# A change to a kernel

A Trainium2 kernel in raw Bass. Each change is traced through the code before it is run; then its result is given, and at the end why.

## The inputs

From the reference program:

~~~python
kernel_name = 'mk_hybrid_d2_jaxref_r8_10b596'
~~~

The reference program's inputs, by name, type and shape:

~~~text
L0_attn_a_x: float32 [1, 2048, 128]
L0_attn_a_W_in: float32 [3072, 128]
L0_attn_a_b_in: float32 [3072]
L0_attn_a_W_out: float32 [128, 1024]
L0_attn_a_b_out: float32 [128]
L0_attn_b_qkv_w: float32 [384, 128]
L0_attn_b_qkv_b: float32 [384]
L0_attn_b_kn_g: float32 [8]
L0_attn_b_kn_b: float32 [8]
L0_attn_b_vn_g: float32 [8]
L0_attn_b_vn_b: float32 [8]
L0_attn_b_temperature: float32 [16, 1, 1]
L0_attn_b_attn_bias: float32 [16, 8, 8]
L0_attn_b_p1_w: float32 [128, 128]
L0_attn_b_p1_b: float32 [128]
L0_attn_b_p2_w: float32 [128, 128]
L0_attn_b_p2_b: float32 [128]
L0_ffn_gate_w1: float32 [128, 128]
L0_ffn_gate_b1: float32 [128]
L0_ffn_gate_w2: float32 [8, 128]
L0_ffn_gate_b2: float32 [8]
L0_ffn_W1: float32 [512, 128]
L0_ffn_b1: float32 [512]
L0_ffn_W2: float32 [128, 512]
L0_ffn_b2: float32 [128]
L0_ffn_TW1: float32 [8, 512, 128]
L0_ffn_Tb1: float32 [8, 512]
L0_ffn_TW2: float32 [8, 128, 512]
L0_ffn_Tb2: float32 [8, 128]
L1_attn_a_Wq: float32 [128, 128]
L1_attn_a_bq: float32 [128]
L1_attn_a_Wk: float32 [128, 128]
L1_attn_a_bk: float32 [128]
L1_attn_a_Wv: float32 [128, 128]
L1_attn_a_bv: float32 [128]
L1_attn_a_Wo: float32 [128, 128]
L1_attn_a_bo: float32 [128]
L1_attn_b_ln_g: float32 [128]
L1_attn_b_ln_b: float32 [128]
L1_attn_b_qkv_w: float32 [384, 128]
L1_attn_b_qkv_b: float32 [384]
L1_attn_b_gate_w: float32 [128, 128]
L1_attn_b_gate_b: float32 [128]
L1_attn_b_proj_w: float32 [128, 128]
L1_attn_b_proj_b: float32 [128]
L1_ffn_W_r: float32 [128, 128]
L1_ffn_W_k: float32 [128, 128]
L1_ffn_W_v: float32 [128, 128]
L1_ffn_mu_r: float32 [128]
L1_ffn_mu_k: float32 [128]
~~~

## The kernel

This version passes the check below. Parts that the changes do not touch are left out, as marked.

~~~python
from contextlib import ExitStack
import numpy as np
import concourse.bass as bass
from concourse import mybir
ALU = mybir.AluOpType
ACT = mybir.ActivationFunctionType
AX_X = mybir.AxisListType.X
F32 = mybir.dt.float32
F32R = mybir.dt.float32r
BF16 = mybir.dt.bfloat16
P = 128
T = 2048
CW = 512
NC = T // CW
NT = T // P
EPS = 1e-5
HEADS = 16
class Scope:
    def __init__(self, nc, stack, prefix):
        self.nc, self.stack, self.prefix = nc, stack, prefix
    def sb(self, name, shape, dt=F32):
        return self.stack.enter_context(self.nc.sbuf_tensor(f"{self.prefix}_{name}", shape, dt))
    def ps(self, name, shape, dt=F32):
        return self.stack.enter_context(self.nc.psum_tensor(f"{self.prefix}_{name}", shape, dt))
    def sem(self, name):
        return self.stack.enter_context(self.nc.semaphore(f"{self.prefix}_{name}"))
def chunk(c):
    return slice(c * CW, (c + 1) * CW)
def tile(t):
    return slice(t * P, (t + 1) * P)
class Norm:
    def __init__(self, scope):
        self.mean, self.centred, self.squared, self.var, self.std, self.diag, self.spread, self.out, self.recip = (
            scope.sem(n) for n in ("mean", "centred", "squared", "var", "std", "diag", "spread", "out", "recip"))
        self.runs = 0
def layernorm(nc, norm, const, x, out):
    b = NC * norm.runs
    norm.runs += 1
    with ExitStack() as stack:
# ... lines 40 to 47 left out
        with nc.Block(no_gpsimd_drain=True) as block:
            @block.tensor
            def _(pe):
                def variances(c):
                    pe.wait_ge(norm.squared, b + c + 1)
                    for j in range(4):
                        last = nc.tensor.matmul(var[:, c, j:j + 1], sq[:, tile(4 * c + j)], const["mean"][:, 0:1],
                                                start=True, stop=True)
                    last.then_inc(norm.var, 1)
                def spread_out(c):
                    pe.wait_ge(norm.diag, b + c + 1)
                    nc.tensor.matmul(spread[:, c], const["ones"][:], diag[:, c].rearrange("p j q -> p (j q)"),
                                     start=True, stop=True).then_inc(norm.spread, 1)
                for c in range(NC):
                    nc.tensor.matmul(spread[:, c], const["mean"][:], x[:, chunk(c)],
# ... lines 63 to 69 left out
            def _(act):
# ... lines 71 to 73 left out
                def root(c):
                    act.wait_ge(norm.var, b + c + 1)
                    nc.scalar.activation(std[:, c], var[:, c, 0:4], ACT.Sqrt, bias=const["eps"][:]).then_inc(norm.std, 1)
# ... lines 77 to 82 left out
            def _(dve):
                def diagonal(c):
# ... lines 85 to 87 left out
                    nc.vector.tensor_tensor(diag[:, c], const["ident"][:, None, :].broadcast_to([P, 4, P]),
                                            rstd[:, c, :, None].broadcast_to([P, 4, P]),
# ... lines 90 to 98 left out
                                            ALU.subtract).then_inc(norm.centred, 1)
                diagonal(0)
                for c in range(1, NC):
                    diagonal(c)
                    scale(c - 1)
                scale(NC - 1)
KD = 64
PAIRS = HEADS * KD // P
MAX_W = 2 * CW
SLOTS = 3
# ... lines 109 to 165 stand in the diff
        wo = s.sb("out_weights", [P, P])
        bias = s.sb("bias", [P, 4])
        vbias = s.sb("value_bias", [P, P])
        cos, sin = trig[:, 0], trig[:, 1]
        obias = s.sb("out_bias", [P, 1])
        t1 = s.sb("turned", [P, 2, CW])
        t2 = s.sb("straight", [P, 2, CW])
        y = s.sb("rotated", [P, 2, CW])
        q_hi = [s.sb(f"q_hi{h}", [P, T], F32R) for h in range(2)]
        q_lo = [s.sb(f"q_lo{h}", [KD + 1, T], F32R) for h in range(2)]
        k_st = [s.sb(f"k_stack{h}", [P, T], F32R) for h in range(2)]
        k_one = [s.sb(f"k_one{h}", [KD + 1, T], F32R) for h in range(2)]
        v = s.sb("values", [P, NT, P])
        part = s.sb("part_max", [P, NC, 2, 4, 2])
        mx = s.sb("maxima", [P, NC, 2, 4])
        rows = s.sb("max_rows", [8, 2, P], F32R)
        probs = s.sb("probs", [P, PROBS, 2, CW])
        acc_p = s.sb("den_even", [P, 2, 2, CW])
        acc_d = s.sb("den_odd", [P, 2, 2, CW])
        zero = s.sb("zero", [P, 2])
        log_den = s.sb("log_den", [P, CW])
        rden = s.sb("rden", [P, CW])
        yv = s.sb("attended", [P, 2, CW])
        slot = s.ps("slot", [P, SLOTS, 2, CW])
        acc_y = s.ps("acc_y", [P, 2, CW])
        loaded = s.sem("weights_loaded")
        out_loaded = s.sem("out_weights_and_bias_loaded")
        filled = s.sem("slots_filled")
        dve_read = s.sem("slots_read_dve")
        act_read = s.sem("slots_read_act")
        turned = s.sem("rope_turned")
# ... lines 197 to 203 stand in the diff
        pool_added = s.sem("added_even")
        dve_added = s.sem("added_odd")
        rden_done = s.sem("rden_done")
        y_done = s.sem("attended_done")
# ... lines 208 to 260 stand in the diff
                        elif kind == "v":
                            c = p[2]
                            for j in range(4):
                                last = nc.tensor.matmul(sl[:, 0, tile(j)], n[:, tile(4 * c + j)],
# ... lines 265 to 273 stand in the diff
                                k0 = g * MAX_W + b * CW
                                diagonal = k0 + m == (qt + 1) * P
# ... lines 276 to 292 stand in the diff
                            diagonal = kt >= 4 * c
                            for h in range(2):
                                nc.tensor.matmul(sl[:, h, a:], k_st[h][:, tile(kt)], q_hi[h][:, q0:q0 + m],
                                                 start=True, stop=False)
# ... lines 297 to 326 stand in the diff
                                last = nc.tensor.matmul(o, const["ones"][:, 0:KD], acc_d[:, c % 2, h],
                                                        start=False, stop=True)
# ... lines 329 to 349 stand in the diff
                                    outs = (q_hi[h][0:KD, chunk(c)], q_hi[h][KD:P, chunk(c)])
                                else:
                                    outs = (k_st[h][hi_rows[h], chunk(c)], k_one[h][0:KD, chunk(c)])
                                for o in outs:
# ... lines 354 to 431 stand in the diff
                                else:
# ... lines 433 to 498 stand in the diff
                        elif kind == "max":
# ... lines 500 to 519 stand in the diff
TERMS = [(0, 0), (0, 1), (1, 0), (0, 2), (2, 0), (1, 1)]
KROWS = len(TERMS) * HD
PAIRS_H = HEADS // 2
QUADS = HEADS // 4
INVERT_AFTER = 3
GROUPS = NT * NC
DVE_HEADS = 8
def head_at(pos):
    return pos // 4 + 4 * (pos % 4)
def project_narrow(nc, n, wq, wk, wv, bq, bk, bv, v, q_stack, scratch):
    with ExitStack() as stack:
# ... lines 531 to 533 left out
        parts = s.sb("parts", [P, 2, PARTS, T], BF16)
# ... lines 535 to 537 left out
        hi_done = s.sem("hi_done")
        rest_done = s.sem("rest_done")
        mid_done = s.sem("mid_done")
        lo_done = s.sem("lo_done")
        v_read = s.sem("v_read_q_stack_cleared")
        stored = s.sem("parts_stored")
        items = [(w, c) for c in range(NC) for w in range(2)]
        with nc.Block(no_gpsimd_drain=True) as block:
            @block.tensor
            def _(pe):
                for i, (w, c) in enumerate(items):
                    nc.tensor.matmul(acc[:, i], (wq, wk)[w], n[:, chunk(c)], start=True,
                                     stop=True).then_inc(projected, 1)
                for g in range(4):
                    pe.wait_ge(full_done, g + 1)
                    for j in range(4):
                        last = nc.tensor.matmul(acc[:, g, tile(j)], n[:, tile(4 * g + j)], wv, start=True, stop=True)
                    last.then_inc(projected, 1)
            @block.vector
            def _(dve):
                for i, (w, c) in enumerate(items):
# ... lines 559 to 561 left out
                for i, (w, c) in enumerate(items):
                    dve.wait_ge(full_done, i + 1)
                    dve.wait_ge(hi_done, i + 1)
                    nc.vector.tensor_tensor(rest[:, w, chunk(c)], full[:, w, chunk(c)], parts[:, w, 0, chunk(c)],
                                            ALU.subtract).then_inc(rest_done, 1)
                for i, (w, c) in enumerate(items):
                    dve.wait_ge(rest_done, i + 1)
                    dve.wait_ge(mid_done, i + 1)
                    nc.vector.tensor_tensor(parts[:, w, 2, chunk(c)], rest[:, w, chunk(c)], parts[:, w, 1, chunk(c)],
                                            ALU.subtract).then_inc(lo_done, 1)
                for g in range(4):
                    dve.wait_ge(projected, 8 + g + 1)
                    nc.vector.tensor_tensor(v[:, 4 * g:4 * g + 4], acc[:, g].rearrange("p (t e) -> p t e", t=4),
                                            bv[:, None, :].broadcast_to([P, 4, P]), ALU.add).then_inc(v_read, 1)
            @block.scalar
            def _(act):
                for i, (w, c) in enumerate(items):
                    act.wait_ge(full_done, i + 1)
                    nc.scalar.activation(parts[:, w, 0, chunk(c)], full[:, w, chunk(c)], ACT.Copy).then_inc(hi_done, 1)
                for i, (w, c) in enumerate(items):
                    act.wait_ge(rest_done, i + 1)
                    nc.scalar.activation(parts[:, w, 1, chunk(c)], rest[:, w, chunk(c)], ACT.Copy).then_inc(mid_done, 1)
# ... lines 584 to 588 left out
            def _(sp):
                sp.wait_ge(hi_done, len(items))
                for w in range(2):
                    sp.dma_start(scratch[w, 0], parts[:, w, 0]).then_inc(stored, 16)
                sp.wait_ge(mid_done, len(items))
                for w in range(2):
                    sp.dma_start(scratch[w, 1], parts[:, w, 1]).then_inc(stored, 16)
                sp.wait_ge(lo_done, len(items))
                for w in range(2):
                    sp.dma_start(scratch[w, 2], parts[:, w, 2]).then_inc(stored, 16)
                sp.wait_ge(stored, 2 * PARTS * 16)
def stack_parts(nc, q_stack, scratch, k_scratch):
    with ExitStack() as stack:
# ... lines 602 to 605 left out
        with nc.Block(no_gpsimd_drain=True) as block:
            def load(eng, w, dst):
                for t, term in enumerate(TERMS):
                    src = scratch[w, term[w]].rearrange("(pair par d) x -> par d pair x", par=2, d=HD)
                    for par in range(2):
                        r = 64 * par + HD * t
                        eng.dma_start(dst[r:r + HD], src[par]).then_inc(stacked, 16)
# ... lines 613 to 622 left out
def softmax_over_heads(nc, const, x, q_stack, v, k_scratch, w_out, b_out):
    scale = float(1.0 / np.sqrt(np.float32(HD)))
    with ExitStack() as stack:
# ... lines 626 to 629 left out
        mx = s.sb("maxima", [P, 2, CW], BF16)
# ... lines 631 to 633 left out
        slot = s.ps("slot", [P, 2, 2, CW])
# ... lines 635 to 637 left out
        cleared = s.sem("v_and_k_cleared")
        filled = s.sem("slots_filled")
# ... lines 640 to 669 left out
        with nc.Block(no_gpsimd_drain=True) as block:
            @block.sync
            def _(sp):
                def load(kt, buf):
                    for par in range(2):
                        sp.dma_start(kt_stack[64 * par:64 * par + KROWS, buf].rearrange("r (pair two) k -> r pair two k", two=2)
                                     [:, :, par], k_scratch[par][:, :, bass.ts(kt, P)])\
                            .then_inc(k_loaded[buf], 16)
                sp.wait_ge(cleared, 2)
                load(0, 0)
                load(1, 1)
                with sp.Fori(0, NT // 2 - 1) as i:
                    for b in range(2):
                        last_step = 8 * i + 4 * b + 3
                        sp.wait_ge(filled, SL * (exp_pass(last_step) + 1))
# ... lines 685 to 687 left out
            def _(pool):
                nc.gpsimd.memset(v_pad[:], 0.0).then_inc(cleared, 1)
                pool.wait_ge(cleared, 2)
# ... lines 691 to 812 left out
                def maxima(g, b, first_read):
                    dve.wait_ge(read, first_read)
                    r = rounded[:, b]
                    for k, m in enumerate((8, 4, 2, 1)):
                        if k:
                            dve.wait_ge(tree, 4 * g + k)
                        elif not (isinstance(g, int) and g < 2):
                            dve.wait_ge(filled, SL * (exp_pass(g - 2) + 1))
                        o = r[:, 0:m] if m > 1 else mx[:, b:b + 1]
                        nc.vector.tensor_tensor(o, r[:, 0:m], r[:, m:2 * m], ALU.max).then_inc(tree, 1)
# ... lines 823 to 875 left out
        added = s.sem("x_added")
# ... lines 877 to 957 left out
        old = s.sb("before", [P, 2, T])
# ... lines 959 to 971 left out
        value = s.sem("value_products")
        multiplied = s.sem("multiplied")
        added = s.sem("x_added")
# ... lines 975 to 1041 left out
        step = s.sem("norm_steps")
# ... lines 1043 to 1053 left out
        added = s.sem("x_added")
# ... lines 1055 to 1179 left out
        items = [(m, c) for c in range(NC) for m in range(2)]
# ... lines 1181 to 1255 left out
        cleared = s.sem("cleared")
# ... lines 1257 to 1259 left out
        turned = s.sem("k_turned")
# ... lines 1261 to 1269 left out
        added = s.sem("x_added")
# ... lines 1271 to 1395 left out
    def __init__(self, nc, scope, dram, names, label):
        self.nc, self.dram, self.names = nc, dram, names
        self.sem = scope.sem(f"{label}_loaded")
        self.tiles = {k: scope.sb(f"w_{k}", list(dram[k].shape), dram[k].dtype) for k in names}
# ... lines 1400 to 1516 left out
    for pos in range(HEADS):
# ... lines 1518 to 1535 left out
    rows = lambda r: np.broadcast_to(r, (P,) + r.shape)
# ... lines 1537 to 1580 left out
def kernel(**inputs):
# ... lines 1582 to 1585 left out
    dram = {k: nc.dram_tensor(f"in_{k}", v.shape, mybir.dt.from_np(v.dtype), kind="ExternalInput").ap()
# ... lines 1587 to 1591 left out
~~~

## The check

Each version is built for the chip and then run in the instruction-level simulator with its race detector on. The run must end, and the outputs must be finite and agree with the reference within bounds. A version can fail by a data race, a semaphore race, a deadlock, NaN or inf, wrong values, a read of memory that it has not written, or a refusal by the build. The simulator fills memory that was never written with NaN and refuses most reads of bytes that still belong to an earlier tile.

## Change 1, to the kernel above

~~~diff
--- before.py
+++ after.py
@@ -109,57 +109,101 @@
 PROBS = 4
 LAG = 2
 PAIR_COLS = 6 * P
-def pair_schedule():
-    def needs(c):
-        return ([("rope", "dve", 0, c), ("rope", "dve", 1, c), ("hi", None, 0, c), ("v", "dve", c), ("hi", None, 1, c),
-                 ("lo", None, 0, c), ("lo", None, 1, c)] +
-                [("max", "dve", h, qt, g) for qt in range(4 * c, 4 * c + 4) for h in range(2)
-                 for g in range(qt // 8 + 1)])
-    plan = needs(0) + [("turn", "act", 0)]
-    late = []
+def pair_schedule(following):
+    ahead = {}
+    def place(c, kts, items):
+        for k, item in enumerate(items):
+            ahead.setdefault((c, kts[k * len(kts) // len(items)]), []).append(item)
+    place(0, range(0, 4), prepare(2))
+    place(1, range(0, 6), maxima(2))
+    place(1, [6], [TURN[2]])
+    place(2, range(0, 4), prepare(3))
+    place(2, range(4, 10), maxima(3))
+    place(2, [10], [TURN[3]])
+    if following:
+        place(3, range(6, 9), prepare(0))
+        place(3, range(9, 12), maxima(0))
+        place(3, range(11, 14), prepare(1))
+        place(3, [14], [TURN[0]])
+    plan = []
     for c in range(NC):
         keys = 4 * c + 4
-        ahead = (needs(c + 1) if c + 1 < NC else [])
-        emitted = 0
         for kt in range(keys):
             plan.append(("score", "act", c, kt))
-            late.append([LAG, ("value", None, c, kt)])
-            if kt == keys - 1:
-                late.append([LAG + 2, ("den", "act", c)])
-                late.append([LAG + 5, ("out", "dve", c)])
-            for item in late:
-                item[0] -= 1
-            plan += [item[1] for item in late if item[0] < 0]
-            late = [item for item in late if item[0] >= 0]
-            due = (kt + 1) * len(ahead) // keys
-            if c == 0 or kt < keys - 1:
-                plan += ahead[emitted:due]
-                emitted = due
-        plan += ahead[emitted:]
-        if c + 1 < NC:
-            plan.append(("turn", "act", c + 1))
-    plan += [item[1] for item in sorted(late, key=lambda item: item[0])]
-    return plan
+            if kt >= LAG:
+                plan.append(("value", None, c, kt - LAG))
+            elif c:
+                plan.append(("value", None, c - 1, 4 * c + kt - LAG))
+            if c and kt == DEN_STEP:
+                plan.append(("den", "act", c - 1))
+            if c and kt == OUT_STEP:
+                plan.append(("out", "dve", c - 1))
+            plan += ahead.get((c, kt), [])
+    last = maxima(1) if following else []
+    for item in [("value", None, NC - 1, NT - 2), ("value", None, NC - 1, NT - 1), ("den", "act", NC - 1),
+                 ("out", "dve", NC - 1)]:
+        plan += last[:2]
+        last = last[2:]
+        plan.append(item)
+    return plan + ([TURN[1]] if following else [])
+def prepare(c):
+    return [("rope", "dve", 1, c), ("rope", "dve", 0, c), ("hi", None, 1, c), ("lo", None, 1, c), ("hi", None, 0, c),
+            ("v", "dve", c), ("lo", None, 0, c)]
+def maxima(c):
+    return [("max", "dve", h, qt, g) for qt in range(4 * c, 4 * c + 4) for h in range(2) for g in range(qt // 8 + 1)]
+DEN_STEP = LAG
+OUT_STEP = LAG + 1
+TURN = [("turn", "act", c) for c in range(NC)]
+def added_to(c, kt):
+    return (c, kt + 2) if c and kt < 2 else (c, kt)
+def last_maximum(c):
+    return maxima(c)[-1]
+INCREMENTS = {
+    "filled": lambda p: 1 if p[1] else 0,
+    "dve_read": lambda p: 1 if p[1] == "dve" else 0,
+    "act_read": lambda p: 1 if p[1] == "act" else 0,
+    "rotated": lambda p: 1 if p[0] == "rope" else 0,
+    "hi_done": lambda p: 4 if p[0] == "hi" else 0,
+    "lo_done": lambda p: 2 if p[0] == "lo" else 0,
+    "max_done": lambda p: 1 if p[0] == "max" and p == last_maximum(p[3] // 4) else 0,
+    "row_loaded": lambda p: 32 if p[0] == "turn" else 0,
+    "value_done": lambda p: 1 if p[0] == "value" else 0,
+    "pool_added": lambda p: 1 if p[0] == "value" and p[3] % 2 == 0 and added_to(*p[2:]) == p[2:] else 0,
+    "dve_added": lambda p: 1 if p[0] == "value" and p[3] % 2 == 1 and added_to(*p[2:]) == p[2:] else 0,
+    "cleared": lambda p: 1 if p[0] == "value" and p[2:] == (0, 1) else 0,
+    "rden_done": lambda p: 1 if p[0] == "den" else 0,
+    "y_done": lambda p: 1 if p[0] == "den" else 0,
+}
+class Section:
+    def __init__(self, plan, start, turn=None, i=0):
+        self.plan, self.start, self.turn, self.i = plan, start, turn, i
+        self.fills = [p for p in plan if p[1]]
+        self.scores = [p for p in plan if p[0] == "score"]
+    def within(self, i):
+        return Section(self.plan, self.start, self.turn, i)
+    def before(self, sem):
+        return self.start[sem] + (self.i * self.turn[sem] if self.turn else 0)
+    def after(self, sem, step, pos=None):
+        at = self.plan.index(step) if step in self.plan else None
+        if at is None or (pos is not None and at >= pos):
+            return self.before(sem)
+        return self.before(sem) + sum(INCREMENTS[sem](p) for p in self.plan[:at + 1])
 def attention_a(nc, const, x, n, w_pairs, bias_pairs, value_bias, out_bias, trig):
-    plan = pair_schedule()
-    fills = [p for p in plan if p[1]]
-    fill_no = {p: i for i, p in enumerate(fills)}
-    dve_slots = {p: i for i, p in enumerate([p for p in fills if p[1] == "dve"])}
-    act_slots = {p: i for i, p in enumerate([p for p in fills if p[1] == "act"])}
-    scores = [p for p in plan if p[0] == "score"]
-    step_no = {p[2:]: i for i, p in enumerate(scores)}
-    NF, ND, NA, NS = len(fills), len(dve_slots), len(act_slots), len(scores)
-    def width(c, kt):
-        return CW - first(c, kt)
+    first_plan = prepare(0) + prepare(1) + maxima(0) + [TURN[0]] + maxima(1) + [TURN[1]]
+    loop_plan = pair_schedule(True)
+    last_plan = pair_schedule(False)
+    per_turn = {sem: sum(inc(p) for p in loop_plan) for sem, inc in INCREMENTS.items()}
+    at_loop = {sem: sum(inc(p) for p in first_plan) for sem, inc in INCREMENTS.items()}
+    lead = Section(first_plan, {sem: 0 for sem in INCREMENTS})
+    body = Section(loop_plan, at_loop, per_turn)
+    tail = Section(last_plan, {sem: at_loop[sem] + (PAIRS - 1) * per_turn[sem] for sem in INCREMENTS})
+    def run(eng, section_of):
+        section_of(lead)
+        with eng.Fori(0, PAIRS - 1) as i:
+            section_of(body.within(i))
+        section_of(tail)
     def first(c, kt):
         return max(0, kt - 4 * c) * P
-    pool_adds = [k for k in step_no if k[1] % 2 == 0 and (k[1] > 0 or k[0] == 0)]
-    dve_adds = [k for k in step_no if k[1] % 2 == 1 and (k[1] > 1 or k[0] == 0)]
-    added_no = {k: i for adds in (pool_adds, dve_adds) for i, k in enumerate(adds)}
-    for c in range(1, NC):
-        added_no[(c, 0)], added_no[(c, 1)] = added_no[(c, 2)], added_no[(c, 3)]
-    NPA, NDA = len(pool_adds), len(dve_adds)
-    last_needed = max(dve_slots[("rope", "dve", 1, NC - 1)], dve_slots[("v", "dve", NC - 1)]) + 1
     with ExitStack() as stack:
         s = Scope(nc, stack, "aa")
         w = s.sb("weights", [P, 5 * P])
@@ -197,7 +241,6 @@
         rotated = s.sem("rope_rotated")
         hi_done = s.sem("hi_written")
         lo_done = s.sem("lo_written")
-        part_done = s.sem("part_max_done")
         max_done = s.sem("max_done")
         row_loaded = s.sem("max_rows_loaded")
         value_done = s.sem("value_products")
@@ -208,53 +251,61 @@
         prepared = s.sem("ones_and_zeros_prepared")
         cleared = s.sem("den_odd_cleared")
         x_biased = s.sem("x_biased")
-        HI_PER_CHUNK = 8
         hi_rows = {0: slice(0, KD), 1: slice(KD, P)}
+        def slot_of(sec, p):
+            return slot[:, sec.fills.index(p) % SLOTS]
+        def probs_of(sec, c, kt):
+            return probs[:, sec.scores.index(("score", "act", c, kt)) % PROBS]
         with nc.Block(no_gpsimd_drain=True) as block:
             @block.sync
             def _(sp):
-                sp.dma_start(obias[:], out_bias).then_inc(out_loaded, 16)
                 def load(i):
                     sp.dma_start(w[:], w_pairs[:, bass.ts(i, PAIR_COLS)][:, 0:5 * P]).then_inc(loaded, 16)
                     sp.dma_start(bias[:], bias_pairs[:, bass.ts(i, 4)]).then_inc(loaded, 16)
                     sp.dma_start(vbias[:], value_bias[:, bass.ts(i, P)]).then_inc(loaded, 16)
                 def load_out(i):
                     sp.dma_start(wo[:], w_pairs[:, bass.ts(i, PAIR_COLS)][:, 5 * P:]).then_inc(out_loaded, 16)
-                def max_rows(i, c):
-                    sp.wait_ge(act_read, i * NA + act_slots[("turn", "act", c)] + 1)
-                    for h in range(2):
-                        dst = q_lo[h][KD:KD + 1, chunk(c)].rearrange("o (j q) -> o j q", j=4)
-                        sp.dma_start(dst.bitcast(F32), rows[4 * h:4 * h + 4, c % 2, :].bitcast(F32)).then_inc(row_loaded, 16)
                 load(0)
+                sp.dma_start(obias[:], out_bias).then_inc(out_loaded, 16)
                 load_out(0)
-                with sp.Fori(0, PAIRS - 1) as i:
-                    for c in range(NC - 1):
-                        max_rows(i, c)
-                    sp.wait_ge(dve_read, i * ND + last_needed)
-                    load(i + 1)
-                    max_rows(i, NC - 1)
-                    sp.wait_ge(filled, i * NF + fill_no[("out", "dve", NC - 1)] + 1)
-                    load_out(i + 1)
-                for c in range(NC):
-                    max_rows(PAIRS - 1, c)
+                def section(sec):
+                    for p in sec.plan:
+                        if p[0] == "turn":
+                            c = p[2]
+                            sp.wait_ge(act_read, sec.after("act_read", p))
+                            for h in range(2):
+                                dst = q_lo[h][KD:KD + 1, chunk(c)].rearrange("o (j q) -> o j q", j=4)
+                                sp.dma_start(dst.bitcast(F32), rows[4 * h:4 * h + 4, c % 2, :].bitcast(F32))\
+                                    .then_inc(row_loaded, 16)
+                        elif p == ("v", "dve", NC - 1) and sec.turn:
+                            sp.wait_ge(dve_read, sec.after("dve_read", p))
+                            load(sec.i + 1)
+                        elif p == ("out", "dve", NC - 1) and sec.turn:
+                            sp.wait_ge(filled, sec.after("filled", p))
+                            load_out(sec.i + 1)
+                run(sp, section)
             @block.tensor
             def _(pe):
                 pe.wait_ge(prepared, 3)
-                with pe.Fori(0, PAIRS) as i:
-                    pe.wait_ge(loaded, (i + 1) * 48)
-                    for p in plan:
+                def section(sec):
+                    if sec is not lead:
+                        pe.wait_ge(dve_read, sec.before("dve_read"))
+                        pe.wait_ge(act_read, sec.before("act_read"))
+                    for pos, p in enumerate(sec.plan):
                         kind = p[0]
                         if p[1]:
-                            no = fill_no[p]
+                            no = sec.fills.index(p)
                             if no >= SLOTS:
-                                before = fills[no - SLOTS]
-                                if before[1] == "dve":
-                                    pe.wait_ge(dve_read, i * ND + dve_slots[before] + 1)
+                                old = sec.fills[no - SLOTS]
+                                if old[1] == "dve":
+                                    pe.wait_ge(dve_read, sec.after("dve_read", old))
                                 else:
-                                    pe.wait_ge(act_read, i * NA + act_slots[before] + 1)
-                            sl = slot[:, no % SLOTS]
+                                    pe.wait_ge(act_read, sec.after("act_read", old))
+                            sl = slot_of(sec, p)
                         if kind == "rope":
                             _, _, which, c = p
+                            if c == 0 and which == 1:
+                                pe.wait_ge(loaded, 48 if sec is lead else (sec.i + 2) * 48)
                             for b in range(2):
                                 last = nc.tensor.matmul(sl[:, b], w[:, tile(2 * which + b)], n[:, chunk(c)],
                                                         start=True, stop=True)
@@ -265,9 +316,9 @@
                                                         w[:, tile(4)], start=True, stop=True)
                         elif kind == "max":
                             _, _, h, qt, g = p
-                            if h == 0 and g == 0 and qt % 4 == 0:
-                                pe.wait_ge(hi_done, i * NC * HI_PER_CHUNK + (qt // 4 + 1) * HI_PER_CHUNK)
-                                pe.wait_ge(lo_done, i * NC * 4 + (qt // 4 + 1) * 4)
+                            if p == maxima(qt // 4)[0]:
+                                pe.wait_ge(hi_done, sec.after("hi_done", ("hi", None, 0, qt // 4), pos))
+                                pe.wait_ge(lo_done, sec.after("lo_done", ("lo", None, 0, qt // 4), pos))
                             keys = min(MAX_W, (qt + 1) * P - g * MAX_W)
                             for b in range((keys + CW - 1) // CW):
                                 m = min(CW, keys - b * CW)
@@ -276,17 +327,17 @@
                                 last = nc.tensor.matmul(sl[:, b, 0:m], q_hi[h][:, tile(qt)], k_st[h][:, k0:k0 + m],
                                                         start=True, stop=not diagonal)
                                 if diagonal:
-                                    last = nc.tensor.matmul(sl[:, b, m - P:m], const["ident_bf"][:], const["mask_q"][:],
-                                                            start=False, stop=True)
+                                    last = nc.tensor.matmul(sl[:, b, m - P:m], const["ident_bf"][:],
+                                                            const["mask_q"][:], start=False, stop=True)
                         elif kind == "turn":
                             c = p[2]
-                            pe.wait_ge(max_done, i * NC + c + 1)
+                            pe.wait_ge(max_done, sec.after("max_done", last_maximum(c), pos))
                             last = nc.tensor.transpose(sl[0:8, 0, 0:P], mx[:, c].rearrange("p h j -> p (h j)"),
                                                        const["ident"][:])
                         elif kind == "score":
                             _, _, c, kt = p
                             if kt == 0:
-                                pe.wait_ge(row_loaded, i * NC * 32 + (c + 1) * 32)
+                                pe.wait_ge(row_loaded, sec.after("row_loaded", TURN[c], pos))
                             a = first(c, kt)
                             q0 = c * CW + a
                             m = CW - a
@@ -297,30 +348,27 @@
                                 last = nc.tensor.matmul(sl[:, h, a:], k_one[h][:, tile(kt)], q_lo[h][:, q0:q0 + m],
                                                         start=False, stop=not diagonal)
                                 if diagonal:
-                                    last = nc.tensor.matmul(sl[:, h, a:a + P], const["ident_bf"][:], const["mask_k"][:],
-                                                            start=False, stop=True)
+                                    last = nc.tensor.matmul(sl[:, h, a:a + P], const["ident_bf"][:],
+                                                            const["mask_k"][:], start=False, stop=True)
                         elif kind == "value":
                             _, _, c, kt = p
-                            step = step_no[(c, kt)]
-                            pe.wait_ge(act_read, i * NA + act_slots[("score", "act", c, kt)] + 1)
-                            if kt == 0 and c < 2:
-                                pe.wait_ge(y_done, i * NC)
-                            elif kt == 0:
-                                pe.wait_ge(y_done, i * NC + c - 1)
+                            pe.wait_ge(act_read, sec.after("act_read", ("score", "act", c, kt)))
+                            if kt == 0:
+                                pe.wait_ge(y_done, sec.after("y_done", ("den", "act", (c - 2) % NC), pos))
                             if kt == 4 * c:
-                                pe.wait_ge(dve_read, i * ND + dve_slots[("v", "dve", c)] + 1)
+                                pe.wait_ge(dve_read, sec.after("dve_read", ("v", "dve", c), pos))
                             a = first(c, kt)
                             for h in range(2):
-                                last = nc.tensor.matmul(acc_y[KD * h:KD * h + KD, c % 2, a:], v[:, kt, KD * h:KD * h + KD],
-                                                        probs[:, step % PROBS, h, a:],
+                                last = nc.tensor.matmul(acc_y[KD * h:KD * h + KD, c % 2, a:],
+                                                        v[:, kt, KD * h:KD * h + KD], probs_of(sec, c, kt)[:, h, a:],
                                                         start=(kt == 0), stop=(kt == 4 * c + 3))
                             last.then_inc(value_done, 1)
                         elif kind == "den":
                             c = p[2]
-                            pe.wait_ge(pool_added, i * NPA + added_no[(c, 4 * c + 2)] + 1)
-                            pe.wait_ge(dve_added, i * NDA + added_no[(c, 4 * c + 3)] + 1)
+                            pe.wait_ge(pool_added, sec.after("pool_added", ("value", None, c, 4 * c + 2)))
+                            pe.wait_ge(dve_added, sec.after("dve_added", ("value", None, c, 4 * c + 3)))
                             if c == 0:
-                                pe.wait_ge(cleared, i + 1)
+                                pe.wait_ge(cleared, sec.after("cleared", ("value", None, 0, 1)))
                             for h in range(2):
                                 o = sl[KD * h:KD * h + KD, 0]
                                 nc.tensor.matmul(o, const["ones"][:, 0:KD], acc_p[:, c % 2, h], start=True, stop=False)
@@ -329,21 +377,20 @@
                         elif kind == "out":
                             c = p[2]
                             if c == 0:
-                                pe.wait_ge(out_loaded, 16 + (i + 1) * 16)
-                            pe.wait_ge(y_done, i * NC + c + 1)
+                                pe.wait_ge(out_loaded, 16 + ((sec.i if sec.turn else PAIRS - 1) + 1) * 16)
+                            pe.wait_ge(y_done, sec.after("y_done", ("den", "act", c)))
                             last = nc.tensor.matmul(sl[:, 0], wo[:], yv[:, c % 2], start=True, stop=True)
                         if p[1]:
                             last.then_inc(filled, 1)
-                    pe.wait_ge(dve_read, (i + 1) * ND)
-                    pe.wait_ge(act_read, (i + 1) * NA)
+                run(pe, section)
             @block.scalar
             def _(act):
                 nc.scalar.preload_act_table_set("natural_log_exp_and_others")
-                with act.Fori(0, PAIRS) as i:
-                    for p in plan:
+                def section(sec):
+                    for pos, p in enumerate(sec.plan):
                         if p[0] == "hi":
                             _, _, which, c = p
-                            act.wait_ge(rotated, i * NC * 2 + 2 * c + which + 1)
+                            act.wait_ge(rotated, sec.after("rotated", ("rope", "dve", which, c)))
                             for h in range(2):
                                 src = y[KD * h:KD * h + KD, which]
                                 if which == 0:
@@ -354,78 +401,67 @@
                                     nc.scalar.activation(o, src, ACT.Copy).then_inc(hi_done, 1)
                         if p[1] != "act":
                             continue
-                        act.wait_ge(filled, i * NF + fill_no[p] + 1)
-                        sl = slot[:, fill_no[p] % SLOTS]
+                        sl = slot_of(sec, p)
                         if p[0] == "turn":
                             c = p[2]
-                            if c >= 2:
-                                act.wait_ge(row_loaded, i * NC * 32 + (c - 1) * 32)
-                            else:
-                                act.wait_ge(row_loaded, i * NC * 32)
+                            act.wait_ge(filled, sec.after("filled", p))
+                            if sec is not lead:
+                                act.wait_ge(row_loaded, sec.after("row_loaded", TURN[(c - 2) % NC], pos))
                             nc.scalar.activation(rows[:, c % 2], sl[0:8, 0, 0:P], ACT.Copy,
                                                  scale=-1.0).then_inc(act_read, 1)
                         elif p[0] == "den":
-                            c = p[2]
+                            act.wait_ge(filled, sec.after("filled", p))
                             nc.scalar.activation(log_den[:], sl[:, 0], ACT.Ln).then_inc(act_read, 1)
-                            act.wait_ge(act_read, i * NA + act_slots[p] + 1)
-                            act.wait_ge(y_done, i * NC + c)
+                            act.wait_ge(act_read, sec.after("act_read", p))
+                            act.wait_ge(y_done, sec.after("y_done", ("den", "act", (p[2] - 1) % NC), pos))
                             nc.scalar.activation(rden[:], log_den[:], ACT.Exp, scale=-1.0).then_inc(rden_done, 1)
                         else:
                             _, _, c, kt = p
-                            step = step_no[(c, kt)]
-                            old = scores[step - PROBS][2:] if step >= PROBS else None
-                            if old:
-                                act.wait_ge(value_done, i * NS + step - PROBS + 1)
-                                old_add = old if old in pool_adds or old in dve_adds else (old[0], old[1] + 2)
-                                if old[1] % 2 == 0:
-                                    act.wait_ge(pool_added, i * NPA + added_no[old_add] + 1)
-                                else:
-                                    act.wait_ge(dve_added, i * NDA + added_no[old_add] + 1)
-                            elif step == 0:
-                                act.wait_ge(value_done, i * NS)
-                                act.wait_ge(pool_added, i * NPA)
-                                act.wait_ge(dve_added, i * NDA)
+                            act.wait_ge(filled, sec.after("filled", p))
+                            no = sec.scores.index(p)
+                            old = sec.scores[(no - PROBS) % len(sec.scores)][2:]
+                            act.wait_ge(value_done, sec.after("value_done", ("value", None) + old, pos))
+                            if no < PROBS or old[1] % 2 == 0:
+                                act.wait_ge(pool_added, sec.after("pool_added", ("value", None) + added_to(*old), pos))
+                            if no < PROBS or old[1] % 2 == 1:
+                                act.wait_ge(dve_added, sec.after("dve_added", ("value", None) + added_to(*old), pos))
                             a = first(c, kt)
-                            nc.scalar.activation(probs[:, step % PROBS, :, a:], sl[:, :, a:], ACT.Exp,
+                            nc.scalar.activation(probs_of(sec, c, kt)[:, :, a:], sl[:, :, a:], ACT.Exp,
                                                  scale=1.0 / 8.0).then_inc(act_read, 1)
+                run(act, section)
             @block.gpsimd
             def _(pool):
                 nc.gpsimd.memset(zero[:], 0.0).then_inc(prepared, 1)
                 pool.wait_ge(prepared, 3)
-                def add(i, c, kt, los):
-                    k = added_no[(c, kt)]
-                    pool.wait_ge(lo_done, i * NC * 4 + los)
-                    pool.wait_ge(act_read, i * NA + act_slots[("score", "act", c, kt)] + 1)
-                    if k:
-                        pool.wait_ge(pool_added, i * NPA + k)
-                    a = first(c, kt)
-                    src = probs[:, step_no[(c, kt)] % PROBS, :, a:]
-                    dst = acc_p[:, c % 2, :, a:]
-                    if kt == 2 and c >= 2:
-                        pool.wait_ge(filled, i * NF + fill_no[("den", "act", c - 2)] + 1)
-                    elif k == 0:
-                        pool.wait_ge(filled, i * NF)
-                    if kt == 0:
-                        nc.gpsimd.tensor_tensor(dst, src, zero[:, :, None].broadcast_to([P, 2, CW]),
-                                                ALU.add).then_inc(pool_added, 1)
-                    elif kt == 2 and c >= 1:
-                        nc.gpsimd.tensor_tensor(dst, probs[:, step_no[(c, 0)] % PROBS], src,
-                                                ALU.add).then_inc(pool_added, 1)
-                    else:
-                        nc.gpsimd.tensor_tensor(dst, dst, src, ALU.add).then_inc(pool_added, 1)
-                with pool.Fori(0, PAIRS) as i:
-                    los = adds = 0
-                    for p in plan:
-                        if p[0] == "value" and p[2:] in pool_adds:
-                            add(i, *p[2:], los)
-                            adds += 1
+                def section(sec):
+                    adds, subtractions = sec.before("pool_added"), sec.before("lo_done")
+                    for pos, p in enumerate(sec.plan):
+                        if INCREMENTS["pool_added"](p):
+                            _, _, c, kt = p
+                            pool.wait_ge(pool_added, adds)
+                            pool.wait_ge(lo_done, subtractions)
+                            adds = sec.after("pool_added", p)
+                            pool.wait_ge(act_read, sec.after("act_read", ("score", "act", c, kt)))
+                            a = first(c, kt)
+                            src = probs_of(sec, c, kt)[:, :, a:]
+                            dst = acc_p[:, c % 2, :, a:]
+                            if kt == 0 or (c and kt == 2):
+                                pool.wait_ge(filled, sec.after("filled", ("den", "act", (c - 2) % NC), pos))
+                            if kt == 0:
+                                nc.gpsimd.tensor_tensor(dst, src, zero[:, :, None].broadcast_to([P, 2, CW]),
+                                                        ALU.add).then_inc(pool_added, 1)
+                            elif c and kt == 2:
+                                nc.gpsimd.tensor_tensor(dst, probs_of(sec, c, 0), src,
+                                                        ALU.add).then_inc(pool_added, 1)
+                            else:
+                                nc.gpsimd.tensor_tensor(dst, dst, src, ALU.add).then_inc(pool_added, 1)
                         elif p[0] == "lo":
                             _, _, which, c = p
-                            pool.wait_ge(pool_added, i * NPA + adds)
+                            pool.wait_ge(pool_added, adds)
                             for h in range(2):
-                                pool.wait_ge(lo_done, i * NC * 4 + los)
-                                los += 1
-                                pool.wait_ge(hi_done, i * NC * 8 + c * 8 + 4 * which + 2 * h + 2)
+                                pool.wait_ge(lo_done, subtractions)
+                                subtractions = sec.after("lo_done", p) - 1 + h
+                                pool.wait_ge(hi_done, sec.after("hi_done", ("hi", None, which, c)))
                                 if which == 0:
                                     r = slice(KD * h, KD * h + KD)
                                     src_hi, o = q_hi[h][r, chunk(c)], q_lo[h][0:KD, chunk(c)]
@@ -433,66 +469,60 @@
                                     src_hi, o = k_st[h][hi_rows[h], chunk(c)], k_st[h][hi_rows[1 - h], chunk(c)]
                                 nc.gpsimd.tensor_tensor(o, y[KD * h:KD * h + KD, which], src_hi.bitcast(F32),
                                                         ALU.subtract).then_inc(lo_done, 1)
+                run(pool, section)
             @block.vector
             def _(dve):
                 for h in range(2):
                     nc.vector.memset(k_one[h][KD:KD + 1, :].bitcast(F32), 1.0).then_inc(prepared, 1)
                 dve.wait_ge(out_loaded, 32)
-                with dve.Fori(0, PAIRS) as i:
-                    dve.wait_ge(loaded, (i + 1) * 48)
-                    def add(c, kt):
-                        if kt == 1 and c > 0:
-                            return
-                        dve.wait_ge(act_read, i * NA + act_slots[("score", "act", c, kt)] + 1)
-                        k = added_no[(c, kt)]
-                        dve.wait_ge(dve_added, i * NDA + k)
+                def section(sec):
+                    def add(p, pos):
+                        _, _, c, kt = p
+                        dve.wait_ge(act_read, sec.after("act_read", ("score", "act", c, kt)))
+                        dve.wait_ge(dve_added, sec.after("dve_added", p) - 1)
                         a = first(c, kt)
-                        src = probs[:, step_no[(c, kt)] % PROBS, :, a:]
+                        src = probs_of(sec, c, kt)[:, :, a:]
                         dst = acc_d[:, c % 2, :, a:]
                         if kt == 1:
                             nc.vector.memset(acc_d[:, c % 2, :, 0:a], 0.0).then_inc(cleared, 1)
                             nc.vector.tensor_copy(dst, src).then_inc(dve_added, 1)
-                        elif kt == 3 and c > 0:
-                            if c >= 2:
-                                dve.wait_ge(filled, i * NF + fill_no[("den", "act", c - 2)] + 1)
-                            nc.vector.tensor_tensor(dst, probs[:, step_no[(c, 1)] % PROBS], src,
-                                                    ALU.add).then_inc(dve_added, 1)
+                        elif kt == 3 and c:
+                            dve.wait_ge(filled, sec.after("filled", ("den", "act", (c - 2) % NC), pos))
+                            nc.vector.tensor_tensor(dst, probs_of(sec, c, 1), src, ALU.add).then_inc(dve_added, 1)
                         else:
                             nc.vector.tensor_tensor(dst, dst, src, ALU.add).then_inc(dve_added, 1)
-                    parts = 0
-                    for p in plan:
+                    for pos, p in enumerate(sec.plan):
                         kind = p[0]
-                        if kind == "value":
-                            if p[3] % 2 == 1:
-                                add(p[2], p[3])
-                            continue
+                        if INCREMENTS["dve_added"](p):
+                            add(p, pos)
                         if kind == "den":
                             c = p[2]
-                            dve.wait_ge(rden_done, i * NC + c + 1)
-                            dve.wait_ge(value_done, i * NS + step_no[(c, 4 * c + 3)] + 1)
+                            dve.wait_ge(rden_done, sec.after("rden_done", p))
+                            dve.wait_ge(value_done, sec.after("value_done", ("value", None, c, 4 * c + 3)))
                             nc.vector.tensor_tensor(yv[:, c % 2], acc_y[:, c % 2], rden[:],
                                                     ALU.mult).then_inc(y_done, 1)
                         if p[1] != "dve":
                             continue
-                        no = fill_no[p]
-                        sl = slot[:, no % SLOTS]
-                        dve.wait_ge(filled, i * NF + no + 1)
+                        sl = slot_of(sec, p)
                         if kind == "rope":
                             _, _, which, c = p
-                            k = i * NC * 2 + 2 * c + which
+                            if c == 0 and which == 1:
+                                dve.wait_ge(loaded, 48 if sec is lead else (sec.i + 2) * 48)
+                            dve.wait_ge(filled, sec.after("filled", p))
                             nc.vector.scalar_tensor_tensor(t1[:, which], sl[:, 1], bias[:, 2 * which + 1:2 * which + 2],
                                                            cos[:, chunk(c)], ALU.add, ALU.mult).then_inc(turned, 1)
                             nc.vector.scalar_tensor_tensor(t2[:, which], sl[:, 0], bias[:, 2 * which:2 * which + 1],
                                                            sin[:, chunk(c)], ALU.add, ALU.mult).then_inc(dve_read, 1)
-                            dve.wait_ge(turned, k + 1)
-                            dve.wait_ge(dve_read, i * ND + dve_slots[p] + 1)
-                            if c:
-                                dve.wait_ge(hi_done, i * NC * 8 + (c - 1) * 8 + 4 * which + 4)
-                                dve.wait_ge(lo_done, i * NC * 4 + (c - 1) * 4 + 2 * which + 2)
+                            dve.wait_ge(turned, sec.after("rotated", p))
+                            dve.wait_ge(dve_read, sec.after("dve_read", p))
+                            if not (sec is lead and c == 0):
+                                dve.wait_ge(hi_done, sec.after("hi_done", ("hi", None, which, (c - 1) % NC), pos))
+                                dve.wait_ge(lo_done, sec.after("lo_done", ("lo", None, which, (c - 1) % NC), pos))
                             nc.vector.tensor_tensor(y[:, which], t1[:, which], t2[:, which],
                                                     ALU.add).then_inc(rotated, 1)
                         elif kind == "v":
                             c = p[2]
+                            dve.wait_ge(filled, sec.after("filled", p))
                             nc.vector.tensor_tensor(v[:, 4 * c:4 * c + 4], sl[:, 0].rearrange("p (t e) -> p t e", e=P),
                                                     vbias[:, None, :].broadcast_to([P, 4, P]),
                                                     ALU.add).then_inc(dve_read, 1)
@@ -500,20 +530,23 @@
                             _, _, h, qt, g = p
                             c, j = qt // 4, qt % 4
                             keys = min(MAX_W, (qt + 1) * P - g * MAX_W)
+                            dve.wait_ge(filled, sec.after("filled", p))
                             o = part[:, c, h, j, g:g + 1] if c >= 2 else mx[:, c, h, j:j + 1]
                             nc.vector.tensor_reduce(o, sl.rearrange("p b m -> p (b m)")[:, 0:keys], AX_X,
                                                     ALU.max).then_inc(dve_read, 1)
-                            if qt % 4 == 3 and h == 1 and g == qt // 8:
-                                dve.wait_ge(dve_read, i * ND + dve_slots[p] + 1)
+                            if p == last_maximum(c):
+                                dve.wait_ge(dve_read, sec.after("dve_read", p))
                                 if c >= 2:
                                     nc.vector.tensor_reduce(mx[:, c], part[:, c], AX_X, ALU.max).then_inc(max_done, 1)
                                 else:
                                     dve.sem_inc(max_done, 1)
                         elif kind == "out":
                             c = p[2]
+                            dve.wait_ge(filled, sec.after("filled", p))
                             nc.vector.tensor_tensor(x[:, chunk(c)], sl[:, 0], x[:, chunk(c)],
                                                     ALU.add).then_inc(dve_read, 1)
-                dve.wait_ge(dve_read, PAIRS * ND)
+                run(dve, section)
+                dve.wait_ge(dve_read, tail.after("dve_read", ("out", "dve", NC - 1)))
                 nc.vector.tensor_scalar(x[:], x[:], obias[:, 0:1], None, ALU.add).then_inc(x_biased, 1)
 HD = P // HEADS
 PARTS = 3
~~~

### Trace

1. The diff, hunk by hunk.
 - `pair_schedule(following)` places the next chunk's, and the next pair's, preparation inside the score stream. `INCREMENTS` and `Section` replace the hand-made numbering.
 - `attention_a` is split into `lead`, `body` (a loop of `PAIRS - 1`) and `tail`. `part_done` and `HI_PER_CHUNK` go; `slot_of` and `probs_of` come.
 - sync: weight reloads into `w`, `bias`, `vbias`, `wo`, and row DMAs into `q_lo`.
 - tensor: slot reuse, `loaded`, `hi_done`, `lo_done`, `max_done`, `row_loaded`, `y_done`, `dve_read` and `cleared` waits.
 - scalar: `rows`, `log_den`, `rden` and the reuse of the `probs` slots.
 - gpsimd: `acc_p` adds and the low parts. vector: `acc_d` adds, rope, maxima, output.

2. Slots across sections. `fills.index(p) % SLOTS` restarts at 0 in each section, whatever the last slot was. Can a new fill land on an unread slot? On entry PE executes `pe.wait_ge(dve_read, sec.before("dve_read"))` and the same for `act_read`, so every earlier slot has been read. The `probs` index restarts too, but 4+8+12+16 = 40 scores is a multiple of 4.

3. Early preparation of the next pair. `place(3, range(6, 9), prepare(0))` rewrites chunk 0 of `q_hi`, `k_st`, `k_one` and `v` while c = 3 still runs. Scores (3,0) to (3,3) read key tiles 0 to 3, and value (3,3) is emitted at kt = 5; both precede kt = 6 on PE. The writers follow `filled` of the later rope or v fill, and the Trainium skill's TensorE page says matmuls start and complete in program order. Chunk 1 is rewritten from kt = 11, when scores up to (3,11) and values up to (3,9) have been issued, past tile 7. Maxima of chunks 2 and 3, which read old keys, sit in c = 1 and c = 2. This place closes.

4. Weights. `load(sec.i + 1)` waits for the read of `("v", "dve", 3)`, at c = 2, the last user of the old `w`; the next rope for chunk 0, at c = 3, waits `(sec.i + 2) * 48`. For i = 0 that is 96, both loads complete. `wo` is reloaded after `out` of chunk 3 has filled, and `out` of chunk 0 waits 32, 48 and so on. Consistent.

5. Row DMAs. Turns come as 0, 1 in `lead`, then 2, 3, 0, 1. Could two in flight meet one wait ambiguously? Turn 3 follows score (2,0) on PE, which waited for turn 2's full 32. Turns 0 and 1 may overlap, but the next wait on them is `before("row_loaded")`, the total of both. `rows[:, c % 2]` reuse is covered the same way: turn 2 gets the whole previous section's count.

6. Accumulators. `acc_d` for c = 0 is cleared without a `filled` wait; however DVE itself has passed `rden_done` of den 2, which follows that den's PE read. `acc_p` for c = 0 waits `before("filled")`, for c = 1 also, for c = 2 den 0's fill at (1,2). Value (2,0) waits `y_done` after den 0. These hold.

7. Reuse of `probs`, on ACT. The lines are
 `old = sec.scores[(no - PROBS) % len(sec.scores)][2:]` and
 `act.wait_ge(pool_added, sec.after("pool_added", ("value", None) + added_to(*old), pos))`.
 `after` returns `self.before(sem)` where `at >= pos`. Is the wanted step always earlier in the plan when it belongs to this section?
 - First scores: no = 0 has old = (3,12), later in the plan, so the previous section's total is waited for. That is the intended use.
 - no = 4, score (1,0): old = (0,0); `added_to` leaves c = 0 unchanged; value (0,0) was emitted at (0,2). Correct.
 - no = 8, score (1,4): old = (1,0). `added_to(1, 0)` gives (1,2). `plan.append(("score", "act", c, kt))` comes before `plan.append(("value", None, c, kt - LAG))` in the same iteration, so value (1,2) stands just after score (1,4). Hence `at > pos`, and the wait falls to `before("pool_added")`, the count from before this section.

8. What is left unprotected? Pool does its add for (1,2) as `nc.gpsimd.tensor_tensor(dst, probs_of(sec, c, 0), src, ...)`, reading score index 4, slot 4 % 4 = 0. ACT's exp for score (1,4), index 8, writes slot 8 % 4 = 0. The removed code waited `added_no[old_add] + 1` with no position test, so it covered this add even though it lies later in the plan.

9. Does another chain order them? The `value_done` wait is for value (1,0), emitted at (1,2); it covers PE's read only. `filled` for score (1,4) needs slots read by ACT and DVE, never Pool's (1,2) add. Pool's add waits `act_read` of score (1,2), which orders it after that exp but not before exp (1,4). Nothing on ACT between (1,2) and (1,4) waits for `pool_added` of (1,2): score (1,2) has old (0,2) and score (1,3) has old (0,3), an odd tile waiting on `dve_added`. den 0 waits chunk 0's adds only. So the read and the write are unordered.

10. The odd side repeats it: score (1,5) has old (1,1), `added_to` gives (1,3), and value (1,3) follows score (1,5). The wait is `before("dve_added")`, while DVE reads `probs_of(sec, c, 1)` in that add. The same at c = 2 and 3, in every body turn and the tail. In time too it is close: Pool reads two inputs of 1024 elements at about 2.6 cycles each (the Trainium skill's GPSIMD page), over 2 µs, while ACT has only exp (1,3), about 1 µs, before it begins overwriting.

11. Deadlock ahead of this? In `lead`, ropes, hi, lo and maxima wait on no later plan item; the first low part waits counts already due. `out_loaded` reaches 32 from two DMAs. The `turned` wait uses `rotated` numbers, one each per rope. No cycle appears, so the run reaches score (1,4) of the first body turn.

12. Forecast: the missing wait on the combined add leaves ACT's write of a `probs` slot unordered with Pool's read of it, on every schedule as far as the semaphores go. The race detector should report that before any output is compared; wrong values would be the second consequence.

Verdict before the run: it fails with a data race (chance of passing: 4 in 100).

### Result

The version failed with a data race.

~~~text
RaceCondition: Single-core race (core 0)
WRITE(aa_probs) without proper synchronization with prior op READ(aa_probs) which is Pool instruction #21, but this WRITE is only synchronized with Pool instructions through #20.
Prior Instruction I-2731 :  PL TensorTensor wait:S[aa_slots_filled]>=R[Pool_tmp_2698] out=[dt.float32@aa_den_even_set+1024:[[2048, 128], [1, 1024]]] in=[dt.float32@aa_probs_set:[[4096, 128], [1, 1024]], dt.float32@aa_probs_set+2048:[[4096, 128], [1, 1024]]] op=AluOpType.add  update:S[aa_added_even]++1
Current Instruction I-2041 : ACT Activation wait:S[aa_added_even]>=R[Activation_tmp_1943] out=[dt.float32@aa_probs_set:[[4096, 128], [1, 1024]]] in=[dt.float32@aa_slot_set:[[3072, 128], [1, 1024]], 0, 0.125, 0] func=ActivationFunctionType.Exp  update:S[aa_slots_read_act]++1
~~~

## Trying a fix

Steps 7 to 9 found this fault. Pool #21 reads `aa_probs_set` at +0 and +2048, slots 0 and 2, into `den_even` +1024: the combined add of (1,2). ACT's exp overwrites slot 0, synchronised only through #20. Step 10's odd twin needs the same full count.

~~~diff
--- before.py
+++ after.py
@@ -422,8 +422,9 @@
                             old = sec.scores[(no - PROBS) % len(sec.scores)][2:]
                             act.wait_ge(value_done, sec.after("value_done", ("value", None) + old, pos))
+                            limit = pos if no < PROBS else None
                             if no < PROBS or old[1] % 2 == 0:
-                                act.wait_ge(pool_added, sec.after("pool_added", ("value", None) + added_to(*old), pos))
+                                act.wait_ge(pool_added, sec.after("pool_added", ("value", None) + added_to(*old), limit))
                             if no < PROBS or old[1] % 2 == 1:
-                                act.wait_ge(dve_added, sec.after("dve_added", ("value", None) + added_to(*old), pos))
+                                act.wait_ge(dve_added, sec.after("dve_added", ("value", None) + added_to(*old), limit))
                             a = first(c, kt)
                             nc.scalar.activation(probs_of(sec, c, kt)[:, :, a:], sl[:, :, a:], ACT.Exp,
~~~

From the fifth score on, the old score lies in the same section, so both waits now count its add even when that add stands later in the plan. The first four scores keep the previous section's total. The new risk is a deadlock, but each such add stands directly behind its score and waits only on earlier plan items. A different race, hidden so far in the later turns, remains the larger doubt. Chance of passing: 86 in 100.

The patched version passed the check.

The run confirms that the patched waits order the `probs` writes and make no deadlock; the patched version was not run on a chip. The patch cures the fault: each wait counts just the add that it needs. It gives up only the overlap of an overwriting exp with that add, which was the fault itself. The `dve_added` half was mended too, but neither half was tested alone.

## Why change 1 failed

The rule comes from the code and the message: the overwrite of a slot must wait for every reader of its old contents, even a reader that stands later in the plan than the overwriting step. Before the change `added_no[old_add] + 1` gave that count, with no position test. The Trainium skill's architecture page says that engines synchronize only through semaphores, so a chip could sum overwritten probabilities.

The trace in hindsight. The forecast was right, by the real cause. Step 7 decided it, and steps 8 and 9 name the reader and rule out another chain.

Step 10 is false in "ACT has only exp (1,3), about 1 µs": den 0 stands at (1,2), so ACT also runs its Ln and Exp, 512 columns each, between exp (1,2) and exp (1,4). The missing order does not depend on this.

The odd-side fault of step 10 is in the failing version by the same kind of line, though no message shows it; the patched version removes it there. The recounts of 40 scores, 96 and 32 hold. The results do not test steps 2 to 6 one by one, though the patched version passes with those lines unchanged.

To carry over. When a helper turns "step not yet in program order" into "previous iteration", check every caller whose awaited step belongs to this iteration but stands later in the plan, as a combined add that reads an older buffer does.
